# A change to a kernel

A Trainium2 kernel in raw Bass. Each change is traced through the code before it is run; then its result is given, and at the end why.

## The inputs

From the reference program:

~~~python
kernel_name = 'mk_adj_resnorm_d1_adj_r2_fb9445'
_drawn_inputs = setup_inputs
def setup_inputs(seed: int=0):
    np.random.seed(seed)
    _w = jnp.asarray
    def _rec_inputs():
        import jax
        import jax.numpy as jnp
        _gk = jax.random.key(seed)
        x = -9.806e-05 + 1 * jax.random.normal(jax.random.fold_in(_gk, 1), (4096, 64), jnp.float32)
        _w = (1.0 + jnp.arange(4096, dtype=jnp.float32)) ** (-0.5)
        _w = _w / _w.mean()
        _pij = jnp.clip(0.000488281 * _w[:, None] * _w[None, :], 0.0, 1.0)
        _a = jax.random.uniform(jax.random.fold_in(_gk, 2), (4096, 4096)) < _pij
        adj = _a.astype(jnp.int32)
        return (x, adj)
    x, adj = _rec_inputs()
    def _L0_gnn_setup():
        import jax, jax.numpy as jnp
        import numpy as np
        ALPHA = 0.2
        NEG_BIG = -9000000000000000.0
        key = jax.random.key(seed)
        k1, k2, k3, k4, k5 = jax.random.split(key, 5)
        N, M, F_in, F_out = (4096, 4096, 64, 64)
        item_embs = jax.random.normal(k1, (N, F_in), dtype=jnp.float32)
        entity_embs = jax.random.normal(k2, (M, F_in), dtype=jnp.float32)
        adj = jax.random.randint(k3, (N, M), 0, 2, dtype=jnp.int32)
        W = jax.random.normal(k4, (F_in, F_out), dtype=jnp.float32)
        a = jax.random.normal(k5, (2 * F_out, 1), dtype=jnp.float32)
        return {'item_embs': item_embs, 'entity_embs': entity_embs, 'adj': adj, 'W': W, 'a': a}
    _L0_gnn_all = _L0_gnn_setup()
    _L0_gnn_in = {k: v for k, v in _L0_gnn_all.items() if k in ('entity_embs', 'W', 'a')}
    del _L0_gnn_all
    return {'x': x, 'adj': adj, 'L0_gnn_entity_embs': _L0_gnn_in['entity_embs'], 'L0_gnn_W': _L0_gnn_in['W'], 'L0_gnn_a': _L0_gnn_in['a']}
def setup_inputs(seed=0):
    import zlib
    import numpy as np
    out = dict(_drawn_inputs(seed))
    spreads = {}
    factors = {}
    for name, (base, spread) in spreads.items():
        noise = np.random.default_rng([zlib.crc32(name.encode()), seed]).standard_normal(out[name].shape)
        drawn = base * np.exp(spread * noise) if base else spread * noise
        out[name] = jnp.asarray(drawn.astype(out[name].dtype))
    for name, factor in factors.items():
        out[name] = (out[name] * factor).astype(out[name].dtype)
    return out
~~~

## The kernel

This version passes the check below.

~~~python
import numpy as np
import concourse.bass as bass
from concourse import mybir
from contextlib import ExitStack
P = 128
N, M, F = 4096, 4096, 64
T = 8
SR = T * P
NG = N // SR
NT = N // P
NB = M // P
NP = NB // 2
H = M // 2
PH = 2 * NG
HB = NB // 2
V = 4
Q = M // 4
SLOTS = 4
FA = F + 1
ALPHA = 0.2
BIG = 8192.0
EPS = 1e-5
def attention_layernorm(nc, x, adj, ent, xT, entT, wT, aT, out):
    fp32, bf16, i32 = mybir.dt.float32, mybir.dt.bfloat16, mybir.dt.int32
    ALU, ACT, AX = mybir.AluOpType, mybir.ActivationFunctionType, mybir.AxisListType
    adj_t = adj.rearrange("(g p t) m -> g t p m", g=NG, p=P)
    x_g = x.rearrange("(g p t) f -> g p t f", g=NG, p=P)
    out_g = out.rearrange("(g p t) f -> g p t f", g=NG, p=P)
    ctx = ExitStack()
    with ctx:
        def sb(name, shape, dt):
            return ctx.enter_context(nc.sbuf_tensor(name, shape, dt))
        def sem(name):
            return ctx.enter_context(nc.semaphore(name))
        adj_sb = sb("adj_sb", [P, SLOTS, Q], i32)
        mask = sb("mask", [P, 3, T, H], bf16)
        qn = sb("qn", [P, M], bf16)
        found = sb("found", [P, H], bf16)
        pb = sb("pb", [P, N], fp32)
        ent_sb = sb("ent_sb", [P, NB, FA], fp32)
        x_sb = sb("x_sb", [P, T, F], fp32)
        leaky = sb("leaky", [P, 2, 2 * SR], fp32)
        wts = sb("wts", [P, 2, 2 * SR], fp32)
        diag = sb("diag", [P, 2, T, P], bf16)
        ident = sb("ident", [P, P], bf16)
        wT_sb = sb("wT_sb", [F, F], fp32)
        aT_sb = sb("aT_sb", [F, 2], fp32)
        wa = sb("wa", [F, 2], fp32)
        wa1_rep = sb("wa1_rep", [F, P], fp32)
        wa2_rep = sb("wa2_rep", [F, P], fp32)
        onesf = sb("onesf", [P, P], fp32)
        zrow = sb("zrow", [1, T // 2 * FA], bf16)
        qcol = sb("qcol", [P, NB], fp32)
        q_hi = sb("q_hi", [P, NB], fp32)
        q_lo = sb("q_lo", [P, NB], fp32)
        pcol = sb("pcol", [P, NT], fp32)
        qm = sb("qm", [P, 2], fp32)
        qg = sb("qg", [P, 2], fp32)
        qrange = sb("qrange", [P, 1], fp32)
        qinv = sb("qinv", [P, 1], fp32)
        qoff = sb("qoff", [P, 1], fp32)
        qmin = sb("qmin", [P, 1], fp32)
        top = sb("top", [P, 2, NT], fp32)
        empty = sb("empty", [P, NT], fp32)
        st = sb("st", [P, 4, T], fp32)
        ent_sum = sb("ent_sum", [P, FA], fp32)
        h = sb("h", [P, T, FA], fp32)
        e = sb("e", [P, T, F], fp32)
        y = sb("y", [P, T, F], fp32)
        rinv = sb("rinv", [P, T], fp32)
        mean = sb("mean", [P, T], fp32)
        var = sb("var", [P, T], fp32)
        rstd = sb("rstd", [P, T], fp32)
        mhalf = sb("mhalf", [P, T], fp32)
        y_out = sb("y_out", [P, T, F], fp32)
        turned = mask[0:F, 2, :, :].rearrange("p t m -> p (t m)").bitcast(fp32)
        xT_sb, entT_sb = turned[:, 0:N], turned[:, N:N + M]
        X = [ctx.enter_context(nc.psum_tensor(f"X{i}", [P, SR], fp32)) for i in range(2)]
        acc = [ctx.enter_context(nc.psum_tensor(f"acc{i}", [P, 512], fp32)) for i in range(2)]
        S = [ctx.enter_context(nc.psum_tensor(f"S{i}", [P, 512], fp32)) for i in range(2)]
        w_in = sem("w_in")
        xT_in = sem("xT_in")
        entT_in = sem("entT_in")
        ent_in = sem("ent_in")
        adj_in = [sem(f"adj_in{i}") for i in range(SLOTS)]
        x_in = sem("x_in")
        out_done = sem("out_done")
        ident_done = sem("ident_done")
        const_done = sem("const_done")
        wa_mm = sem("wa_mm")
        wa_done = sem("wa_done")
        cols_mm = sem("cols_mm")
        cols_done = sem("cols_done")
        qmax_done = sem("qmax_done")
        q_all = sem("q_all")
        q_step = sem("q_step")
        q_parts = sem("q_parts")
        rep_done = sem("rep_done")
        row_mm = sem("row_mm")
        q_rows = sem("q_rows")
        p_rows = sem("p_rows")
        sum_mm = sem("sum_mm")
        sum_done = sem("sum_done")
        top_done = sem("top_done")
        mask_done = sem("mask_done")
        st_step = sem("st_step")
        diag_done = sem("diag_done")
        x_done = sem("x_done")
        leaky_done = sem("leaky_done")
        z_done = sem("z_done")
        w_done = sem("w_done")
        w_used = sem("w_used")
        acc_free = sem("acc_free")
        ep_step = sem("ep_step")
        neg_done = sem("neg_done")
        exp_done = sem("exp_done")
        var_done = sem("var_done")
        rstd_done = sem("rstd_done")
        y_done = sem("y_done")
        block = ctx.enter_context(nc.Block())
        qneg = top[:, 0, 0:NB]
        def steps(eng, f, body, head=None):
            body(f, 0)
            if head:
                head()
            with eng.Fori(1, V) as v:
                body(f, v)
        def load(sp, f, v):
            for c in range(SLOTS):
                if not (f == 0 and isinstance(v, int)):
                    sp.wait_ge(mask_done, SLOTS * (V * f + v - 1) + c + 1)
                col = H * (f % 2) + Q * (c % 2)
                sp.dma_start(adj_sb[:, c, :], adj_t[f // 2, 2 * v + c // 2, :, col:col + Q]).then_inc(adj_in[c], 16)
        def store(sp, g):
            sp.wait_ge(y_done, g + 1)
            sp.dma_start(out_g[g], y_out[:, :, :]).then_inc(out_done, 16)
            if g + 1 < NG:
                sp.dma_start(x_sb[:, :, :], x_g[g + 1]).then_inc(x_in, 16)
        def inverse_std(pool, g):
            pool.wait_ge(var_done, g + 1)
            pool.tensor_tensor(rstd[:, :], var[:, :], mhalf[:, :], ALU.pow).then_inc(rstd_done, 1)
        def elu_exp(act, g):
            act.wait_ge(neg_done, g + 1)
            act.activation(e[:, :, :], e[:, :, :], ACT.Exp).then_inc(exp_done, 1)
        @block.sync
        def _(sp):
            sp.dma_start(wT_sb[:, :], wT).then_inc(w_in, 16)
            sp.dma_start(aT_sb[:, :], aT).then_inc(w_in, 16)
            sp.dma_start(entT_sb, entT).then_inc(entT_in, 16)
            load(sp, 0, 0)
            sp.dma_start(xT_sb, xT).then_inc(xT_in, 16)
            with sp.Fori(1, V) as v:
                load(sp, 0, v)
            sp.dma_start(ent_sb[:, :, 0:F], ent.rearrange("(b p) f -> p b f", p=P)).then_inc(ent_in, 16)
            sp.dma_start(x_sb[:, :, :], x_g[0]).then_inc(x_in, 16)
            for f in range(1, PH):
                with sp.Fori(0, V) as v:
                    load(sp, f, v)
                if f >= 5 and f % 2 == 1:
                    store(sp, (f - 5) // 2)
            for g in range((PH - 4) // 2, NG):
                store(sp, g)
            sp.wait_ge(out_done, 16 * NG)
        @block.gpsimd
        def _(pool):
            pool.memset(ident[:, :], 0.0).then_inc(ident_done, 1)
            pool.wait_ge(ident_done, 1)
            pool.affine_select(out=ident[:, :], in_=ident[:, :], compare_op=ALU.not_equal, fill=1.0,
                               base=0, pattern=[[-1, P]], channel_multiplier=1).then_inc(ident_done, 1)
            pool.wait_ge(qmax_done, 2)
            pool.partition_all_reduce(qg[:, :], qm[:, :], P, bass.bass_isa.ReduceOp.max).then_inc(q_all, 1)
            def make_masks(f, v):
                for c in range(SLOTS):
                    pool.wait_ge(adj_in[c], 16 * (V * f + v + 1))
                    pool.tensor_scalar(mask[:, f % 3, 2 * v + c // 2, Q * (c % 2):Q * (c % 2) + Q], adj_sb[:, c, :],
                                       1.0, 0.0, ALU.min, ALU.max).then_inc(mask_done, 1)
            for f in range(PH):
                if f == 2:
                    pool.wait_ge(cols_mm, 2)
                if f >= 3:
                    pool.wait_ge(x_done, HB * (f - 2))
                for v in range(V):
                    make_masks(f, v)
                if f >= 4 and f % 2 == 0:
                    inverse_std(pool, f // 2 - 2)
            for g in range((PH - 4) // 2, NG):
                inverse_std(pool, g)
        @block.scalar
        def _(act):
            for c in range(8):
                act.wait_ge(row_mm, 9 + c)
                act.activation(pb[:, 512 * c:512 * c + 512], S[c % 2][:, :], ACT.Copy).then_inc(p_rows, 1)
            act.wait_ge(p_rows, 8)
            act.wait_ge(q_parts, 1)
            def weights(slot, block):
                for b in range(2):
                    part = wts[:, slot, SR * b:SR * b + SR]
                    act.activation(part, part, ACT.Exp, bias=q_lo[:, bass.ds(block + b, 1)]).then_inc(w_done, 1)
            def scores(f, v):
                for c in range(2):
                    k = HB // 2 * f + 2 * v + c
                    if not (f == 0 and isinstance(v, int)):
                        act.wait_ge(z_done, 2 * k - 2)
                        weights(c, (HB * (f % 2) - 4 + NB) % NB + 2 * c if isinstance(v, int)
                                else HB * (f % 2) + 4 * v + 2 * c - 4)
                    for b in range(2):
                        act.activation(leaky[:, c, SR * b:SR * b + SR], pb[:, SR * (f // 2):SR * (f // 2) + SR],
                                       ACT.Relu, bias=q_hi[:, bass.ds(HB * (f % 2) + 4 * v + 2 * c + b, 1)],
                                       scale=1 - ALPHA).then_inc(leaky_done, 1)
            for f in range(PH):
                steps(act, f, scores)
                if f % 2 == 0 and f >= 2:
                    elu_exp(act, f // 2 - 1)
            for k in range(NP * NG - 2, NP * NG):
                act.wait_ge(z_done, 2 * k + 2)
                weights(k % 2, 2 * (k % NP))
            elu_exp(act, NG - 1)
        @block.vector
        def _(dve):
            dve.memset(onesf[:, :], 1.0)
            dve.memset(zrow[:, :], 0.0)
            dve.memset(mhalf[:, :], -0.5)
            dve.memset(ent_sb[:, :, F:FA], 1.0).then_inc(const_done, 1)
            dve.wait_ge(wa_mm, 1)
            dve.tensor_copy(wa[:, :], S[0][0:F, 0:2]).then_inc(wa_done, 1)
            dve.wait_ge(cols_mm, 1)
            dve.tensor_copy(qcol[:, :], S[1][:, 0:NB]).then_inc(cols_done, 1)
            dve.wait_ge(cols_done, 1)
            dve.tensor_reduce(qm[:, 0:1], qcol[:, :], AX.X, ALU.max).then_inc(qmax_done, 1)
            dve.tensor_scalar(q_hi[:, :], qcol[:, :], 1 - ALPHA, None, ALU.mult)
            dve.tensor_scalar(q_lo[:, :], qcol[:, :], ALPHA, None, ALU.mult).then_inc(q_parts, 1)
            dve.tensor_scalar(qneg, qcol[:, :], -1.0, None, ALU.mult).then_inc(q_step, 1)
            dve.wait_ge(q_step, 1)
            dve.tensor_reduce(qm[:, 1:2], qneg, AX.X, ALU.max).then_inc(qmax_done, 1)
            dve.wait_ge(q_all, 1)
            dve.tensor_scalar(qmin[:, :], qg[:, 1:2], -1.0, None, ALU.mult)
            dve.scalar_tensor_tensor(qrange[:, :], qg[:, 0:1], 1e-3, qg[:, 1:2], ALU.add, ALU.add).then_inc(q_step, 1)
            dve.wait_ge(q_step, 2)
            dve.tensor_scalar(qrange[:, :], qrange[:, :], 1.02, None, ALU.mult).then_inc(q_step, 1)
            dve.wait_ge(q_step, 3)
            dve.reciprocal(qinv[:, :], qrange[:, :]).then_inc(q_step, 1)
            dve.wait_ge(q_step, 4)
            dve.tensor_tensor(qoff[:, :], qg[:, 1:2], qinv[:, :], ALU.mult).then_inc(q_step, 1)
            dve.tensor_scalar(wa2_rep[:, :], onesf[0:F, :], wa[:, 1:2], qinv[0:F, :], ALU.mult,
                              ALU.mult).then_inc(rep_done, 1)
            dve.tensor_scalar(wa1_rep[:, :], onesf[0:F, :], wa[:, 0:1], None, ALU.mult).then_inc(rep_done, 1)
            dve.wait_ge(q_step, 5)
            for c in range(8):
                dve.wait_ge(row_mm, 1 + c)
                dve.tensor_scalar(qn[:, 512 * c:512 * c + 512], S[c % 2][:, :], qoff[:, :], 2.0 ** -7, ALU.add,
                                  ALU.max).then_inc(q_rows, 1)
            dve.wait_ge(q_rows, 8)
            def search(f, t):
                dve.wait_ge(mask_done, 2 * (T * f + t + 1))
                if T * f + t:
                    dve.wait_ge(top_done, T * f + t)
                dve.tensor_tensor_reduce(out=found[:, :], in0=mask[:, f % 3, t, :], in1=qn[:, H * (f % 2):H * (f % 2) + H],
                                         scale=1.0, scalar=0.0, op0=ALU.mult, op1=ALU.max,
                                         accum_out=top[:, f % 2, T * (f // 2) + t:T * (f // 2) + t + 1]).then_inc(top_done, 1)
            def make_diag(g):
                s = slice(T * g, T * g + T)
                n = 6 * g
                dve.wait_ge(top_done, 2 * T * (g + 1))
                dve.tensor_tensor(st[:, 3], top[:, 0, s], top[:, 1, s], ALU.max).then_inc(st_step, 1)
                dve.wait_ge(st_step, n + 1)
                dve.tensor_scalar(empty[:, s], st[:, 3], 0.0, None, ALU.is_le)
                dve.tensor_scalar(st[:, 0], st[:, 3], qrange[:, :], qmin[:, :], ALU.mult, ALU.add).then_inc(st_step, 1)
                dve.wait_ge(st_step, n + 2)
                dve.tensor_tensor(st[:, 1], st[:, 0], pcol[:, s], ALU.add).then_inc(st_step, 1)
                dve.wait_ge(st_step, n + 3)
                dve.tensor_scalar(st[:, 2], st[:, 1], 0.0, 1 - ALPHA, ALU.max, ALU.mult).then_inc(st_step, 1)
                dve.wait_ge(st_step, n + 4)
                dve.scalar_tensor_tensor(st[:, 2], st[:, 0], ALPHA, st[:, 2], ALU.mult, ALU.add).then_inc(st_step, 1)
                dve.wait_ge(st_step, n + 5)
                dve.tensor_scalar(st[:, 3], st[:, 2], -1.0, BIG, ALU.mult, ALU.add).then_inc(st_step, 1)
                dve.wait_ge(st_step, n + 6)
                dve.tensor_tensor(diag[:, g % 2], ident[:, :].unsqueeze(1).to_broadcast([P, T, P]),
                                  st[:, 3].unsqueeze(2).to_broadcast([P, T, P]), ALU.mult).then_inc(diag_done, 1)
            def exponents(k):
                if k >= 2:
                    dve.wait_ge(w_used, k - 1)
                for b in range(2):
                    dve.wait_ge(x_done, 2 * k + b + 1)
                    dve.wait_ge(leaky_done, 2 * k + b + 1)
                    dve.scalar_tensor_tensor(wts[:, k % 2, SR * b:SR * b + SR], X[b][:, :], -BIG,
                                             leaky[:, k % 2, SR * b:SR * b + SR], ALU.add, ALU.add).then_inc(z_done, 1)
            def phase(f):
                for t in range(T):
                    if f + 2 < PH:
                        search(f + 2, t)
                        if f % 2 == 1 and t == T - 1:
                            make_diag(f // 2 + 1)
                    if f % 2 == 0 and f >= 2 and t == 2:
                        take_sums(f // 2 - 1)
                    exponents(HB // 2 * f + t)
                    if f % 2 == 0 and f >= 2 and t == 2:
                        attend(f // 2 - 1)
                if f % 2 == 0 and f >= 2:
                    finish(f // 2 - 1)
            def take_sums(g):
                dve.wait_ge(w_used, NP * g + NP)
                for t in range(T):
                    ins = dve.scalar_tensor_tensor(h[:, t, :], ent_sum[:, :], empty[:, T * g + t:T * g + t + 1],
                                                   acc[t // (T // 2)][:, FA * (t % (T // 2)):FA * (t % (T // 2)) + FA],
                                                   ALU.mult, ALU.add)
                ins.then_inc(acc_free, 1)
            chained = [0]
            def chain(ins):
                chained[0] += 1
                ins.then_inc(ep_step, 1)
                dve.wait_ge(ep_step, chained[0])
            def spread(a):
                return a[:, :].unsqueeze(2).to_broadcast([P, T, F])
            def attend(g):
                dve.wait_ge(acc_free, g + 1)
                dve.wait_ge(x_in, 16 * (g + 1))
                chain(dve.reciprocal(rinv[:, :], h[:, :, F]))
                chain(dve.tensor_tensor(y[:, :, :], h[:, :, 0:F], spread(rinv), ALU.mult))
                chain(dve.tensor_tensor(y[:, :, :], y[:, :, :], x_sb[:, :, :], ALU.add))
                dve.tensor_scalar(e[:, :, :], y[:, :, :], 0.0, None, ALU.min).then_inc(neg_done, 1)
                chain(dve.scalar_tensor_tensor(y[:, :, :], y[:, :, :], 0.0, x_sb[:, :, :], ALU.max, ALU.add))
            def finish(g):
                dve.wait_ge(exp_done, g + 1)
                chain(dve.scalar_tensor_tensor(y[:, :, :], e[:, :, :], -1.0, y[:, :, :], ALU.add, ALU.add))
                chain(dve.tensor_reduce(mean[:, :], y[:, :, :], AX.X, ALU.add))
                chain(dve.tensor_scalar(mean[:, :], mean[:, :], 1.0 / F, None, ALU.mult))
                chain(dve.tensor_tensor(y[:, :, :], y[:, :, :], spread(mean), ALU.subtract))
                chain(dve.tensor_tensor(e[:, :, :], y[:, :, :], y[:, :, :], ALU.mult))
                chain(dve.tensor_reduce(var[:, :], e[:, :, :], AX.X, ALU.add))
                dve.tensor_scalar(var[:, :], var[:, :], 1.0 / F, EPS, ALU.mult, ALU.add).then_inc(var_done, 1)
                dve.wait_ge(rstd_done, g + 1)
                if g >= 1:
                    dve.wait_ge(out_done, 16 * g)
                dve.tensor_tensor(y_out[:, :, :], y[:, :, :], spread(rstd), ALU.mult).then_inc(y_done, 1)
            for f in range(2):
                for t in range(T):
                    search(f, t)
            dve.wait_ge(cols_mm, 2)
            dve.tensor_copy(pcol[:, :], S[1][:, NB:NB + NT]).then_inc(cols_done, 1)
            dve.wait_ge(sum_mm, 1)
            dve.tensor_copy(ent_sum[:, :], S[0][:, 0:FA]).then_inc(sum_done, 1)
            dve.wait_ge(cols_done, 2)
            dve.wait_ge(sum_done, 1)
            make_diag(0)
            for f in range(PH):
                phase(f)
            take_sums(NG - 1)
            attend(NG - 1)
            finish(NG - 1)
        @block.tensor
        def _(pe):
            pe.wait_ge(w_in, 32)
            pe.matmul(S[0][0:F, 0:2], wT_sb[:, :], aT_sb[:, :], start=True, stop=True).then_inc(wa_mm, 1)
            pe.wait_ge(wa_done, 1)
            pe.wait_ge(entT_in, 16)
            for b in range(NB):
                ins = pe.matmul(S[1][:, b:b + 1], entT_sb[:, P * b:P * b + P], wa[:, 1:2], start=True, stop=True)
            ins.then_inc(cols_mm, 1)
            pe.wait_ge(rep_done, 1)
            pe.wait_ge(cols_done, 1)
            for c in range(8):
                if c >= 2:
                    pe.wait_ge(q_rows, c - 1)
                pe.matmul(S[c % 2][:, :], wa2_rep[:, :], entT_sb[:, 512 * c:512 * c + 512],
                          start=True, stop=True).then_inc(row_mm, 1)
            pe.wait_ge(rep_done, 2)
            pe.wait_ge(xT_in, 16)
            for c in range(8):
                if c < 2:
                    pe.wait_ge(q_rows, 7 + c)
                else:
                    pe.wait_ge(p_rows, c - 1)
                pe.matmul(S[c % 2][:, :], wa1_rep[:, :], xT_sb[:, 512 * c:512 * c + 512],
                          start=True, stop=True).then_inc(row_mm, 1)
            pe.wait_ge(p_rows, 8)
            for t in range(NT):
                ins = pe.matmul(S[1][:, NB + t:NB + t + 1], xT_sb[:, P * t:P * t + P], wa[:, 0:1], start=True, stop=True)
            ins.then_inc(cols_mm, 1)
            pe.wait_ge(ent_in, 16)
            pe.wait_ge(const_done, 1)
            for b in range(NB):
                ins = pe.matmul(S[0][:, 0:FA], onesf[:, :], ent_sb[:, b, :], start=(b == 0), stop=(b == NB - 1))
            ins.then_inc(sum_mm, 1)
            pe.wait_ge(ident_done, 2)
            def turn(f, v, c, b):
                for t in range(T):
                    ins = pe.matmul(X[b][:, P * t:P * t + P], mask[:, f % 3, t, bass.ds((4 * v + 2 * c + b) * P, P)],
                                    diag[:, f // 2 % 2, t, :], start=True, stop=True)
                ins.then_inc(x_done, 1)
            def weigh(block, slot):
                for b in range(2):
                    for t in range(T):
                        ins = pe.matmul(acc[t // (T // 2)][:, FA * (t % (T // 2)):FA * (t % (T // 2)) + FA],
                                        wts[:, slot, SR * b + P * t:SR * b + P * t + P],
                                        ent_sb[:, block + b, :], start=False, stop=True, skip_group_check=True)
                ins.then_inc(w_used, 1)
            def step(f, v):
                head = isinstance(v, int)
                for c in range(2):
                    k = HB // 2 * f + 2 * v + c
                    for b in range(2):
                        if not (head and k == 0):
                            pe.wait_ge(z_done, 2 * k + b - 1)
                        turn(f, v, c, b)
                    if not (head and f == 0):
                        pe.wait_ge(w_done, 2 * k - 2)
                        weigh((HB * (f % 2) - 4 + NB) % NB + 2 * c if head else HB * (f % 2) + 4 * v + 2 * c - 4, c)
            def clear_acc(g):
                if g >= 1:
                    pe.wait_ge(acc_free, g)
                for a in acc:
                    pe.matmul(a[:, 0:T // 2 * FA], zrow[0:1, 0:P], zrow[0:1, :], start=True, stop=True)
            for f in range(PH):
                if f % 2 == 0:
                    pe.wait_ge(diag_done, f // 2 + 1)
                steps(pe, f, step, head=(lambda: clear_acc(f // 2)) if f % 2 == 0 else None)
            for c in range(2):
                pe.wait_ge(w_done, 2 * (NP * NG - 1 + c))
                weigh(NB - 4 + 2 * c, c)
def kernel(x, adj, L0_gnn_entity_embs, L0_gnn_W, L0_gnn_a):
    import concourse.bacc as bacc
    from concourse.bass_utils import run_bass_kernel_spmd
    x, adj, ent = np.asarray(x), np.asarray(adj), np.asarray(L0_gnn_entity_embs)
    w, a = np.asarray(L0_gnn_W), np.asarray(L0_gnn_a)
    xT = x.reshape(NG, P, T, F).transpose(3, 0, 2, 1).reshape(F, N)
    arrays = {"x": x, "adj": adj, "ent": ent, "xT": xT, "entT": ent.T, "wT": w.T, "aT": a.reshape(2, F).T}
    arrays = {k: np.ascontiguousarray(v) for k, v in arrays.items()}
    nc = bacc.Bacc("TRN2", target_bir_lowering=False, num_devices=1)
    args = {k: nc.dram_tensor(f"{k}_dram", v.shape, mybir.dt.from_np(v.dtype), kind="ExternalInput").ap()
            for k, v in arrays.items()}
    out = nc.dram_tensor("out_dram", (N, F), mybir.dt.float32, kind="ExternalOutput").ap()
    attention_layernorm(nc, **args, out=out)
    r = run_bass_kernel_spmd(nc, [{f"{k}_dram": v for k, v in arrays.items()}], core_ids=[0])
    return r.results[0]["out_dram"]
~~~

## The check

Each version is built for the chip and then run in the instruction-level simulator with its race detector on. The run must end, and the outputs must be finite and agree with the reference within bounds. A version can fail by a data race, a semaphore race, a deadlock, NaN or inf, wrong values, a read of memory that it has not written, or a refusal by the build. The simulator fills memory that was never written with NaN and refuses most reads of bytes that still belong to an earlier tile.

## Change 1, to the kernel above

~~~diff
--- before.py
+++ after.py
@@ -14,8 +14,8 @@
 PH = 2 * NG
 HB = NB // 2
 V = 4
-Q = M // 4
-SLOTS = 4
+RING = 3 * T + T // 2
+AHEAD = 4
 FA = F + 1
 ALPHA = 0.2
 BIG = 8192.0
@@ -32,8 +32,7 @@
             return ctx.enter_context(nc.sbuf_tensor(name, shape, dt))
         def sem(name):
             return ctx.enter_context(nc.semaphore(name))
-        adj_sb = sb("adj_sb", [P, SLOTS, Q], i32)
-        mask = sb("mask", [P, 3, T, H], bf16)
+        mask = sb("mask", [P, RING, H], bf16)
         qn = sb("qn", [P, M], bf16)
         found = sb("found", [P, H], bf16)
         pb = sb("pb", [P, N], fp32)
@@ -73,7 +72,7 @@
         rstd = sb("rstd", [P, T], fp32)
         mhalf = sb("mhalf", [P, T], fp32)
         y_out = sb("y_out", [P, T, F], fp32)
-        turned = mask[0:F, 2, :, :].rearrange("p t m -> p (t m)").bitcast(fp32)
+        turned = mask[0:F, 2 * T:3 * T, :].rearrange("p t m -> p (t m)").bitcast(fp32)
         xT_sb, entT_sb = turned[:, 0:N], turned[:, N:N + M]
         X = [ctx.enter_context(nc.psum_tensor(f"X{i}", [P, SR], fp32)) for i in range(2)]
         acc = [ctx.enter_context(nc.psum_tensor(f"acc{i}", [P, 512], fp32)) for i in range(2)]
@@ -82,7 +81,7 @@
         xT_in = sem("xT_in")
         entT_in = sem("entT_in")
         ent_in = sem("ent_in")
-        adj_in = [sem(f"adj_in{i}") for i in range(SLOTS)]
+        adj_in = [sem(f"adj_in{i}") for i in range(AHEAD)]
         x_in = sem("x_in")
         out_done = sem("out_done")
         ident_done = sem("ident_done")
@@ -125,17 +124,14 @@
                 head()
             with eng.Fori(1, V) as v:
                 body(f, v)
-        def load(sp, f, v):
-            for c in range(SLOTS):
-                if not (f == 0 and isinstance(v, int)):
-                    sp.wait_ge(mask_done, SLOTS * (V * f + v - 1) + c + 1)
-                col = H * (f % 2) + Q * (c % 2)
-                sp.dma_start(adj_sb[:, c, :], adj_t[f // 2, 2 * v + c // 2, :, col:col + Q]).then_inc(adj_in[c], 16)
         def store(sp, g):
             sp.wait_ge(y_done, g + 1)
             sp.dma_start(out_g[g], y_out[:, :, :]).then_inc(out_done, 16)
             if g + 1 < NG:
                 sp.dma_start(x_sb[:, :, :], x_g[g + 1]).then_inc(x_in, 16)
+        def all_max(pool):
+            pool.wait_ge(qmax_done, 2)
+            pool.partition_all_reduce(qg[:, :], qm[:, :], P, bass.bass_isa.ReduceOp.max).then_inc(q_all, 1)
         def inverse_std(pool, g):
             pool.wait_ge(var_done, g + 1)
             pool.tensor_tensor(rstd[:, :], var[:, :], mhalf[:, :], ALU.pow).then_inc(rstd_done, 1)
@@ -147,18 +143,10 @@
             sp.dma_start(wT_sb[:, :], wT).then_inc(w_in, 16)
             sp.dma_start(aT_sb[:, :], aT).then_inc(w_in, 16)
             sp.dma_start(entT_sb, entT).then_inc(entT_in, 16)
-            load(sp, 0, 0)
             sp.dma_start(xT_sb, xT).then_inc(xT_in, 16)
-            with sp.Fori(1, V) as v:
-                load(sp, 0, v)
             sp.dma_start(ent_sb[:, :, 0:F], ent.rearrange("(b p) f -> p b f", p=P)).then_inc(ent_in, 16)
             sp.dma_start(x_sb[:, :, :], x_g[0]).then_inc(x_in, 16)
-            for f in range(1, PH):
-                with sp.Fori(0, V) as v:
-                    load(sp, f, v)
-                if f >= 5 and f % 2 == 1:
-                    store(sp, (f - 5) // 2)
-            for g in range((PH - 4) // 2, NG):
+            for g in range(NG):
                 store(sp, g)
             sp.wait_ge(out_done, 16 * NG)
         @block.gpsimd
@@ -167,23 +155,27 @@
             pool.wait_ge(ident_done, 1)
             pool.affine_select(out=ident[:, :], in_=ident[:, :], compare_op=ALU.not_equal, fill=1.0,
                                base=0, pattern=[[-1, P]], channel_multiplier=1).then_inc(ident_done, 1)
-            pool.wait_ge(qmax_done, 2)
-            pool.partition_all_reduce(qg[:, :], qm[:, :], P, bass.bass_isa.ReduceOp.max).then_inc(q_all, 1)
-            def make_masks(f, v):
-                for c in range(SLOTS):
-                    pool.wait_ge(adj_in[c], 16 * (V * f + v + 1))
-                    pool.tensor_scalar(mask[:, f % 3, 2 * v + c // 2, Q * (c % 2):Q * (c % 2) + Q], adj_sb[:, c, :],
-                                       1.0, 0.0, ALU.min, ALU.max).then_inc(mask_done, 1)
-            for f in range(PH):
-                if f == 2:
+            def load(n):
+                f, t = n // T, n % T
+                if f == 2 and t == 0:
                     pool.wait_ge(cols_mm, 2)
-                if f >= 3:
-                    pool.wait_ge(x_done, HB * (f - 2))
-                for v in range(V):
-                    make_masks(f, v)
-                if f >= 4 and f % 2 == 0:
+                if n >= RING and (n - RING) % T == 0:
+                    pool.wait_ge(x_done, HB * ((n - RING) // T + 1))
+                col = H * (f % 2)
+                pool.dma_start(mask[:, n % RING, :], adj_t[f // 2, t, :, col:col + H]).then_inc(adj_in[n % AHEAD], 16)
+            for n in range(AHEAD):
+                load(n)
+            all_max(pool)
+            for n in range(PH * T):
+                f, t = n // T, n % T
+                pool.wait_ge(adj_in[n % AHEAD], 16 * (n // AHEAD + 1))
+                part = mask[:, n % RING, :]
+                pool.tensor_scalar(part, part, 1.0, 0.0, ALU.min, ALU.max).then_inc(mask_done, 1)
+                if n + AHEAD < PH * T:
+                    load(n + AHEAD)
+                if f >= 4 and f % 2 == 0 and t == T - 1:
                     inverse_std(pool, f // 2 - 2)
-            for g in range((PH - 4) // 2, NG):
+            for g in range(NG - 2, NG):
                 inverse_std(pool, g)
         @block.scalar
         def _(act):
@@ -251,10 +243,10 @@
                                   ALU.max).then_inc(q_rows, 1)
             dve.wait_ge(q_rows, 8)
             def search(f, t):
-                dve.wait_ge(mask_done, 2 * (T * f + t + 1))
+                dve.wait_ge(mask_done, T * f + t + 1)
                 if T * f + t:
                     dve.wait_ge(top_done, T * f + t)
-                dve.tensor_tensor_reduce(out=found[:, :], in0=mask[:, f % 3, t, :], in1=qn[:, H * (f % 2):H * (f % 2) + H],
+                dve.tensor_tensor_reduce(out=found[:, :], in0=mask[:, (T * f + t) % RING, :], in1=qn[:, H * (f % 2):H * (f % 2) + H],
                                          scale=1.0, scalar=0.0, op0=ALU.mult, op1=ALU.max,
                                          accum_out=top[:, f % 2, T * (f // 2) + t:T * (f // 2) + t + 1]).then_inc(top_done, 1)
             def make_diag(g):
@@ -277,9 +269,9 @@
                 dve.tensor_tensor(diag[:, g % 2], ident[:, :].unsqueeze(1).to_broadcast([P, T, P]),
                                   st[:, 3].unsqueeze(2).to_broadcast([P, T, P]), ALU.mult).then_inc(diag_done, 1)
             def exponents(k):
-                if k >= 2:
-                    dve.wait_ge(w_used, k - 1)
                 for b in range(2):
+                    if k >= 2:
+                        dve.wait_ge(w_used, 2 * k - 3 + b)
                     dve.wait_ge(x_done, 2 * k + b + 1)
                     dve.wait_ge(leaky_done, 2 * k + b + 1)
                     dve.scalar_tensor_tensor(wts[:, k % 2, SR * b:SR * b + SR], X[b][:, :], -BIG,
@@ -298,7 +290,7 @@
                 if f % 2 == 0 and f >= 2:
                     finish(f // 2 - 1)
             def take_sums(g):
-                dve.wait_ge(w_used, NP * g + NP)
+                dve.wait_ge(w_used, NB * g + NB)
                 for t in range(T):
                     ins = dve.scalar_tensor_tensor(h[:, t, :], ent_sum[:, :], empty[:, T * g + t:T * g + t + 1],
                                                    acc[t // (T // 2)][:, FA * (t % (T // 2)):FA * (t % (T // 2)) + FA],
@@ -384,15 +376,14 @@
             pe.wait_ge(ident_done, 2)
             def turn(f, v, c, b):
                 for t in range(T):
-                    ins = pe.matmul(X[b][:, P * t:P * t + P], mask[:, f % 3, t, bass.ds((4 * v + 2 * c + b) * P, P)],
+                    ins = pe.matmul(X[b][:, P * t:P * t + P], mask[:, (T * f + t) % RING, bass.ds((4 * v + 2 * c + b) * P, P)],
                                     diag[:, f // 2 % 2, t, :], start=True, stop=True)
                 ins.then_inc(x_done, 1)
-            def weigh(block, slot):
-                for b in range(2):
-                    for t in range(T):
-                        ins = pe.matmul(acc[t // (T // 2)][:, FA * (t % (T // 2)):FA * (t % (T // 2)) + FA],
-                                        wts[:, slot, SR * b + P * t:SR * b + P * t + P],
-                                        ent_sb[:, block + b, :], start=False, stop=True, skip_group_check=True)
+            def weigh(block, slot, b):
+                for t in range(T):
+                    ins = pe.matmul(acc[t // (T // 2)][:, FA * (t % (T // 2)):FA * (t % (T // 2)) + FA],
+                                    wts[:, slot, SR * b + P * t:SR * b + P * t + P],
+                                    ent_sb[:, block + b, :], start=False, stop=True, skip_group_check=True)
                 ins.then_inc(w_used, 1)
             def step(f, v):
                 head = isinstance(v, int)
@@ -402,9 +393,10 @@
                         if not (head and k == 0):
                             pe.wait_ge(z_done, 2 * k + b - 1)
                         turn(f, v, c, b)
-                    if not (head and f == 0):
-                        pe.wait_ge(w_done, 2 * k - 2)
-                        weigh((HB * (f % 2) - 4 + NB) % NB + 2 * c if head else HB * (f % 2) + 4 * v + 2 * c - 4, c)
+                        if not (head and f == 0):
+                            pe.wait_ge(w_done, 2 * k - 3 + b)
+                            weigh((HB * (f % 2) - 4 + NB) % NB + 2 * c if head else HB * (f % 2) + 4 * v + 2 * c - 4,
+                                  c, b)
             def clear_acc(g):
                 if g >= 1:
                     pe.wait_ge(acc_free, g)
@@ -415,8 +407,9 @@
                     pe.wait_ge(diag_done, f // 2 + 1)
                 steps(pe, f, step, head=(lambda: clear_acc(f // 2)) if f % 2 == 0 else None)
             for c in range(2):
-                pe.wait_ge(w_done, 2 * (NP * NG - 1 + c))
-                weigh(NB - 4 + 2 * c, c)
+                for b in range(2):
+                    pe.wait_ge(w_done, NB * NG - 3 + 2 * c + b)
+                    weigh(NB - 4 + 2 * c, c, b)
 def kernel(x, adj, L0_gnn_entity_embs, L0_gnn_W, L0_gnn_a):
     import concourse.bacc as bacc
     from concourse.bass_utils import run_bass_kernel_spmd
~~~

### Trace

1. The hunks, in order.
   - Constants: `Q`, `SLOTS` go; `RING` = 28, `AHEAD` = 4.
   - SBUF: `adj_sb` goes; `mask` becomes [P, 28, 2048] bf16.
   - `turned` becomes slots 16..23 of `mask`.
   - `adj_in`: four semaphores, now indexed by `n % AHEAD`.
   - SP: the adjacency loads go; the stores are issued alone; `all_max` becomes a helper.
   - Pool: `load(n)` is a DMA from int32 DRAM into bf16 `mask`, then an in-place clamp incrementing `mask_done` once per tile.
   - DVE: `search` waits and slot; `exponents` and `take_sums` wait on a finer `w_used`.
   - PE: `turn` slot; `weigh` per block; `w_done` waits in `step` and the tail.

2. Space and names. `adj_sb` freed 4·1024·4 = 16384 B. `mask` was 3·8·2048·2 = 98304 B and is 28·4096 = 114688 B, so 16384 B more. Growth is zero. `Q` and `SLOTS` were used only in the removed lines. `turned` is 8·2048 bf16 = 16384 elements = 8192 fp32 = N + M, which fits both slices.

3. Is a casting DMA legal here? `pool.dma_start(mask[:, n % RING, :], adj_t[...])` goes from int32 to bf16. The Trainium skill's DMA page ties a cast to GpSimd issue (SWDGE), and this is GpSimd. Source and destination are both [128, 2048]; each source row is a contiguous 8192 B. 128 partitions give few descriptors. Values 0 and 1 are exact in bf16, and the min/max clamp keeps them.

4. Does the shared DMA semaphore stay unambiguous? Tiles n and n+4 share `adj_in[n % 4]`. At iteration 0 Pool waits for 16 on `adj_in[0]`, clamps, then issues load(4) on it. Iteration 4 waits for 32. Iteration 63 waits for 16·16 = 256 on `adj_in[3]`, its sixteenth load. One DMA per semaphore is in flight, so partial increments cannot mix.

5. Who still reads a slot when its next load lands? Load 28 overwrites slot 0 and waits `x_done` ≥ 16, the end of PE phase 0. Load 36 takes slot 8 after 32. Load 44 takes slot 16 (tile 16, phase 2) after 48. Load 52 takes slot 24 (tile 24, phase 3) after 64; loads 56..59 take slots 0..3, which held tiles 28..31, also phase 3. Load 60 takes slot 4, tile 32, phase 4, after 80. Load 63 takes slot 7, tile 35, also covered. PE increments `x_done` 16 times a phase on each turn's last matmul.

   Are the DVE searches of the old tile covered too? Phases 0 and 1 run after `diag_done` 1, which follows `top_done` ≥ 16; phases 2 and 3 follow diag 2 and `top_done` ≥ 32. So `x_done` carries the searches, and through their `mask_done` waits the old clamp write as well.

6. The first-phase overlay. Load 16 is the first write to slots 16..23 by Pool, and it sits behind `cols_mm` ≥ 2. That increment rides on PE's last read of `xT_sb`, after all reads of `entT_sb`; the SP DMAs into those bytes were awaited through `xT_in` and `entT_in`. Loads 17..23 follow on Pool. Tiles 24..27 use bytes outside the overlay. Closed by `pool.wait_ge(cols_mm, 2)`.

7. Can those Pool waits block progress? Load 16 is issued in iteration 12, with 13 tiles clamped. `cols_mm` 2 needs `q_rows` and `p_rows`, which DVE and ACT give without waiting for any search; `all_max` comes after only four unblocked loads. No cycle.

   Load 28 waits in iteration 24 with 25 tiles clamped. DVE phase 0 searches tiles 16..23 and needs `mask_done` at most 24. Load 36 waits in iteration 32 with 33 clamped; phase 1 needs 32. Load 60 waits in iteration 56 with 57 clamped; phase 4 needs tiles 48..55, so 56. One tile spare each time.

   Inverse_std(0) is in iteration 39 with 40 clamped; `finish(0)` ends phase 2, whose searches need tiles 32..39, exactly 40. Inverse_std(1), iteration 55, has 56 for phase 4's 56. The last two follow the loop, g = 2, 3. Neither cycle closes.

8. The finer `w_used`. Exponents of pair k, block b overwrite half b of slot k % 2, last read by weigh of pair k-2, block b, which is increment 2(k-2)+b+1 = 2k-3+b. The wait is that number: k=2 gives 1 and 2; k=63 gives 123 and 124. `take_sums(0)` waits for 32, which is 16 pairs times two; g=3 waits for 128, the total.

9. The finer `w_done`. ACT emits one per block, in order; pair k-2, block b is number 2k-3+b, and PE waits for it. At k=2: 1 and 2. At k=17: 31 and 32. Tail: 32·4-3 = 125, then 126, 127, 128, pairs 62 and 63. The weigh block index and slot are unchanged, with b added once.

10. Does splitting weigh between the two turns make a circle? PE at k: turn b=0 wants `z_done` 2k-1, weigh wants `w_done` 2k-3, turn b=1 wants `z_done` 2k, weigh wants `w_done` 2k-2. All come from pairs k-1 or k-2. ACT needs `z_done` 2k-2 for those exponentials. DVE at (k,0) wants `w_used` 2k-3 and `x_done` 2k+1, both already behind PE's first block. At k=16,17 the old group's pairs 14,15 are weighed, then `clear_acc(1)` waits `acc_free` 1. DVE reaches `take_sums(0)` after exponents 16 and 17, so `w_used` 32 arrives and the clear follows. For the first group the clear comes after k=0,1, before the first weigh at k=2.

11. PSUM. Turn writes X[b], weigh writes the `acc` banks; X takes four banks, `acc` two, S two. A start flag in X does not reach `acc` bits. The sum order over b, t is as before. DVE reads X[b] before the next turn there, by `z_done`.

12. SP. Store g waits `y_done` g+1 and then reloads `x_sb`; `attend(g)`'s reads precede that `y_done`, and `attend(g+1)` waits `x_in`. Moving `x_g[0]` and `ent` earlier touches fresh buffers. `out_done` reaches 64.

13. Weighing. The riskiest access is the Pool DMA rewriting a ring slot under PE's `turn`; `pool.wait_ge(x_done, HB * ((n - RING) // T + 1))` closes it. The tightest progress point, `inverse_std` in iteration 39, has exactly the masks it needs. No fault stands; a clean run is expected, with small residual doubt on the builder's handling of the casting DMA.

Verdict before the run: it passes the check (chance of passing: 90 in 100).

### Result

The version passed the check.

## Why change 1 passed

A near version deadlocked:

~~~text
DeadlockException: Deadlock detected!
simulate(): machine quiescent with 5 timeline(s) still parked — deadlock:
  Core 0: PE waits for DVE, DVE waits for PL, PL waits for PE.
  The program has branches, so an instruction said to be still to come may never run.
  Core 0: PE is stuck at I-5517 (FusedRegOps, just before kernel.py:378): z_done (Sem132) is 10 and must be >= 11. DVE I-1202 (TensorScalarPtr, kernel.py:276) would add 1, but comes 4 instructions after I-1197, where DVE is stuck; 117 more instructions would add to it.
[cut]
~~~

From that version to this one (the hunks that bear on the fault; 4 others are left out):

~~~diff
--- before.py
+++ after.py
@@ -15,4 +15,5 @@
 HB = NB // 2
 V = 4
+RING = 3 * T + T // 2
 AHEAD = 4
 FA = F + 1
@@ -32,5 +33,5 @@
         def sem(name):
             return ctx.enter_context(nc.semaphore(name))
-        mask = sb("mask", [P, 3, T, H], bf16)
+        mask = sb("mask", [P, RING, H], bf16)
         qn = sb("qn", [P, M], bf16)
         found = sb("found", [P, H], bf16)
@@ -159,8 +160,8 @@
                 if f == 2 and t == 0:
                     pool.wait_ge(cols_mm, 2)
-                if f >= 3 and t == 0:
-                    pool.wait_ge(x_done, HB * (f - 2))
+                if n >= RING and (n - RING) % T == 0:
+                    pool.wait_ge(x_done, HB * ((n - RING) // T + 1))
                 col = H * (f % 2)
-                pool.dma_start(mask[:, f % 3, t, :], adj_t[f // 2, t, :, col:col + H]).then_inc(adj_in[n % AHEAD], 16)
+                pool.dma_start(mask[:, n % RING, :], adj_t[f // 2, t, :, col:col + H]).then_inc(adj_in[n % AHEAD], 16)
             for n in range(AHEAD):
                 load(n)
~~~

Recycling mask slots can close a cycle: Pool waits for PE's turns, PE waits for DVE's exponents, and DVE waits for masks queued behind Pool's wait. `if n >= RING and (n - RING) % T == 0` with `RING = 3 * T + T // 2` prevents it. Load 28, the first to reuse a slot, is issued in iteration 24, after 25 clamps. It waits for `x_done` 16. PE's last turn of phase 0 wants `z_done` 14, which DVE gives after `search(2, 6)` at `mask_done` 23; all of DVE phase 0 needs only 24.

The near version has 24 slots and the same `AHEAD = 4`. Load 24 is issued in iteration 20, after 21 clamps, and waits for `x_done` 16. In phase 0, DVE runs `search(2, t)` before `exponents(t)`. At t = 5 it needs `mask_done` 22, so only pairs 0 to 4 have exponents and `z_done` is 10. PE has turned pairs 0 to 5 (`x_done` 12) and wants 11 for pair 6. The message gives exactly 10 and 11, and the ring PE, DVE, PL. The part shown does not print Pool's or DVE's semaphore, but the count fixes both.

The deciding rule comes from the code: each engine's block is executed in order, so a wait placed for a later load also holds back the clamps behind it. The four extra slots match the four loads of lookahead.

The trace in hindsight. The forecast was right. Step 7 decided it: load 28 waits "with 25 tiles clamped" and phase 0 needs 24. The same count on the 24-slot version gives 21 against 24, which is the printed deadlock. Steps 5 and 6 close the overwrite side, and steps 8 to 10 the finer `w_used` and `w_done` counts; their numbers recount correctly. The pass settles step 13's doubt about the casting DMA for the builder and simulator only; that DMA on a chip is not run.

To carry over. When prefetch DMAs and the compute that publishes tiles share one in-order queue, count the tiles published before each slot-reuse wait and compare them with what the consumers need to satisfy that wait, including any search ahead.
